# A change to a kernel

A Trainium2 kernel in raw Bass. Each change is traced through the code before it is run; then its result is given, and at the end why.

## The inputs

From the reference program:

~~~python
kernel_name = 'mk_flamingo_gated_d1_seqx_r4_5f5b74'
~~~

The reference program's inputs, by name, type and shape:

~~~text
x: float32 [4, 512, 512]
ctx_2048: float32 [4, 1024, 512]
g_xattn: float32 [1]
g_ffn: float32 [1]
L0_xattn_Wq: float32 [512, 512]
L0_xattn_bq: float32 [512]
L0_xattn_Wkv: float32 [512, 1024]
L0_xattn_bkv: float32 [1024]
L0_xattn_Wp: float32 [512, 512]
L0_xattn_bp: float32 [512]
L0_ffn_w1: float32 [2048, 512]
L0_ffn_b1: float32 [2048]
L0_ffn_ln_g: float32 [2048]
L0_ffn_ln_b: float32 [2048]
L0_ffn_w2: float32 [512, 2048]
L0_ffn_b2: float32 [512]
~~~

## The kernel

This version passes the check below. Parts that the changes do not touch are left out, as marked.

~~~python
from contextlib import ExitStack
import numpy as np
import concourse.bass as bass
from concourse import mybir
F32 = mybir.dt.float32
BF16 = mybir.dt.bfloat16
FP16 = mybir.dt.float16
U16 = mybir.dt.uint16
U8 = mybir.dt.uint8
ALU = mybir.AluOpType
ACT = mybir.ActivationFunctionType
AX_X = mybir.AxisListType.X
RADD = bass.bass_isa.ReduceOp.add
P = 128
C = 512
CT = C // P
H = 16
D = C // H
ROWS = 4 * 512
KEYS = 4 * 1024
QT = ROWS // P
KT = KEYS // P
INNER = 2048
IT = INNER // P
EPS = 1e-5
QK_SCALE = float(np.float32(1.0) / np.float32(np.sqrt(D)))
ROUND = 1.5 * 2.0 ** 23
UP16S = 1536.0
LOG255 = float(np.log(255.0))
UNITS = H * QT
WIDTHS = (1536, 1536, 1024)
STARTS = (0, 1536, 3072)
WIDEST = max(WIDTHS)
NCH = len(WIDTHS)
def ds(start, size):
    return bass.ds(start, size)
def after(eng, sem, value):
    if not isinstance(value, int) or value > 0:
        eng.wait_ge(sem, value)
def pipelined(eng, total, unroll, lag, step):
    for g in range(total + lag):
        step(g, g % unroll)
def live(g, total):
    return not isinstance(g, int) or 0 <= g < total
def unit_head(g):
    return g >> 4
def heads(ap):
    return ap.rearrange("p (h d) -> p h d", d=D)
def part(parts, a):
    return parts[:, a * CT:(a + 1) * CT, :].rearrange("p k c -> p (k c)")
def per_head(ap):
    return ap.unsqueeze(2).to_broadcast([P, H, D])
class Core:
    def __init__(self, nc, stack, stage):
        self.nc, self.stack, self.stage = nc, stack, stage
    def sb(self, name, shape, dt):
        return self.stack.enter_context(self.nc.sbuf_tensor(f"{self.stage}_{name}", shape, dt))
    def ps(self, name, shape, dt):
        return self.stack.enter_context(self.nc.psum_tensor(f"{self.stage}_{name}", shape, dt))
    def sem(self, name):
        return self.stack.enter_context(self.nc.semaphore(f"{self.stage}_{name}"))
# ... lines 62 to 78 left out
def project_queries(nc, t, kept, next_loads):
    with ExitStack() as stack:
# ... lines 81 to 83 left out
        X_BUFS = 4
# ... lines 85 to 132 left out
        QPER = 6
        W_LAG = 2
        def store_queries(eng, i, stored):
            eng.wait_ge(q_kept, (i + 1) * QT // 4)
            part = slice(i * ROWS // 4, (i + 1) * ROWS // 4)
            for g in range(H // 4):
                eng.dma_start(t["q_ints"][4 * g:4 * g + 4, :, part].rearrange("h d r -> (h d) r"),
                              q_stage[:, g, part]).then_inc(stored, 16)
# ... lines 141 to 143 left out
                def load_x(g, s):
                    after(sp, xn_ready, g - X_BUFS + 1)
                    sp.dma_start(x_in[s][:, :], x_tiles[:, ds(g, 1), :]).then_inc(x_loaded[s], 16)
                def load_pieces(g, s):
                    after(sp, w_summed, 2 * (g - 1))
                    for w in range(2):
                        sp.dma_start(w_in[w][s][:, :], w_pieces[w][:, ds(g, 1), :]).then_inc(w_loaded[s], 16)
# ... lines 151 to 220 left out
            def _(pool):
                pool.memset(kept["ident32"][:, :], 0.0).then_inc(ident_math, 1)
                pool.wait_ge(ident_math, 1)
                pool.affine_select(out=kept["ident32"][:, :], in_=kept["ident32"][:, :], compare_op=ALU.not_equal,
                                   fill=1.0, base=0, pattern=[[-1, P]], channel_multiplier=1).then_inc(ident_math, 1)
                pool.wait_ge(ident_math, 2)
                pool.tensor_copy(kept["identb"][:, :], kept["ident32"][:, :])
                pool.tensor_copy(kept["ident16"][:, :], kept["ident32"][:, :]).then_inc(const, 1)
                for i in range(3):
                    store_queries(pool, i, q_stored)
                pool.wait_ge(total_ready, 1)
                pool.partition_all_reduce(total_all[:, :], total[:, :], P, RADD).then_inc(total_all_ready, 1)
# ... lines 233 to 293 left out
HEAD_AREA = (KEYS + ROWS) // 2
def key_area(area):
    return area[:, 0:KEYS // 2].bitcast(BF16)
def head_views(area):
    return (key_area(area)[0:3 * D, :], area[:, KEYS // 2:HEAD_AREA].bitcast(BF16)[0:3 * D, :])
IN_BUFS = 4
BLOCK = 512
KEY_BLOCKS = KEYS // BLOCK
def values_area(kept):
    return kept["w1T"][:, :, :].rearrange("p k n -> p (k n)").bitcast(F32)
def value_ints_area(kept):
    return kept["w2T"][:, 0:IT // 2, :].rearrange("p k c -> p (k c)")
def ctx_chunk_area(kept, slot):
    first = IT // 2 + 2 * slot
    return kept["w2T"][:, first:first + 2, :].rearrange("p k c -> p (k c)").bitcast(F32)
def tile_and_piece(t, g):
    ctx_tiles = t["ctx_2048"].rearrange("b (i p) c -> p (b i) c", p=P)
    w1_pieces = t["L0_ffn_w1"].rearrange("(i p) c -> p i c", p=P)
    w2_pieces = t["L0_ffn_w2"].rearrange("(i p) (j c) -> p i j c", p=P, c=C)
    piece = w2_pieces[:, g // 8, g % 8 // 2, :] if g % 2 else w1_pieces[:, g // 2, :]
    return ctx_tiles[:, g, :], piece
def key_part(tile, a):
    return tile[:, :].rearrange("p (h a d) -> p h a d", a=CT, d=D)[:, :, a, :]
def project_keys_values(nc, t, kept, wk, bk, wv, bp, gates, weights_in, gates_in, ctx_in, ctx_loaded, w_in, w_loaded, k_first, q_first):
    with ExitStack() as stack:
        c = Core(nc, stack, "kv")
        PART_BUFS = 4
# ... lines 321 to 332 left out
        TERN_BUFS = 4
        tern = [c.sb(f"tern{i}", [P, C], BF16) for i in range(TERN_BUFS)]
        XB_BUFS = 4
# ... lines 336 to 366 left out
        NPER = 5
        K_STORES = 2
        PER_BLOCK = BLOCK // P
        STEPS = KT + 5
        XB_LOAD, XB_ADD, XB_STORE = 2, 4, 6
        x_tiles = t["x"].rearrange("b (i p) c -> p (b i) c", p=P)
        xb_tiles = t["xb"].rearrange("b (i p) c -> p (b i) c", p=P)
        def row_tile(g, first):
            i = (g - first) // 2
            return i if (g - first) % 2 == 0 and 0 <= i < QT else None
# ... lines 377 to 458 left out
                def round_weights(m):
                    n = m % IN_BUFS
                    act.wait_ge(w_loaded[n], 16 * (m // IN_BUFS + 1))
                    act.activation(w_in[n][:, :], w_in[n][:, :], ACT.Identity,
                                   bias=up_down[:, 0:1], scale=kept["w_scale"][:, m % 2:m % 2 + 1]).then_inc(w_upped, 1)
                    act.wait_ge(w_upped, m + 1)
                    after(act, tern_stored[m % TERN_BUFS], 16 * (m // TERN_BUFS))
                    act.activation(tern[m % TERN_BUFS][:, :], w_in[n][:, :], ACT.Sign, bias=up_down[:, 1:2]).then_inc(tern_ready, 1)
                def keep_values(j):
                    act.wait_ge(v_ready, j + 1)
                    act.activation(values[:, j * BLOCK:(j + 1) * BLOCK], ps_v[:, :], ACT.Identity,
                                   bias=kept["bv"][:, 0:1], scale=1.0).then_inc(v_kept, 1)
# ... lines 471 to 545 left out
                def largest_values(j):
                    dve.wait_ge(v_kept, j + 1)
                    dve.tensor_reduce(v_mag[:, j:j + 1], values[:, j * BLOCK:(j + 1) * BLOCK], AX_X, ALU.max,
                                      apply_absolute_value=True).then_inc(v_math, 1)
                def step(g):
                    if live(g - 1, KT):
                        r = (g - 1) % 2
                        done = NPER * (g - 1)
                        dve.wait_ge(k_ready, g)
                        after(dve, kq_ready, g - 2)
                        after(dve, kv_math, done)
                        dve.tensor_tensor(raw[r][:, :], ps_k[r][:, :], bk[:, :], ALU.add).then_inc(kv_math, 1)
                        dve.wait_ge(kv_math, done + 1)
                        dve.tensor_reduce(small[r][:, 0, :], heads(raw[r][:, :]), AX_X, ALU.max,
                                          apply_absolute_value=True).then_inc(kv_math, 1)
                        dve.wait_ge(kv_math, done + 2)
                        dve.tensor_scalar(small[r][:, 1, :], small[r][:, 0, :], 1.0 / 127.0, 1e-8, ALU.mult, ALU.max).then_inc(kv_math, 1)
                        dve.wait_ge(kv_math, done + 3)
                        dve.reciprocal(small[r][:, 2, :], small[r][:, 1, :]).then_inc(kv_math, 1)
                        dve.wait_ge(kv_math, done + 4)
                        dve.tensor_tensor(heads(norm[r][:, :]), heads(raw[r][:, :]), per_head(small[r][:, 2, :]), ALU.mult).then_inc(kv_math, 1)
                    n = g - 2
                    if live(n, KT):
                        dve.wait_ge(rounded, n + 1)
                        after(dve, rest_low_ready, 2 * n - 3)
                        dve.scalar_tensor_tensor(heads(kq[n % 2][:, :]), heads(norm[n % 2][:, :]), -ROUND, per_head(small[n % 2][:, 1, :]),
                                                 ALU.add, ALU.mult).then_inc(kq_ready, 1)
                    j = (g - 9) // PER_BLOCK
                    if g % PER_BLOCK == 1 and live(j, KEY_BLOCKS):
                        largest_values(j)
                for g in range(STEPS + 1):
                    step(g)
                dve.wait_ge(gates_ready, 1)
                dve.tensor_scalar(kept["w_part"][:, :], kept["w_step"][:, :], 1.0 / 127.0, None, ALU.mult).then_inc(gates_ready, 1)
                dve.wait_ge(gates_ready, 2)
                dve.tensor_scalar(kept["w2_step"][:, :], kept["w_part"][:, 1:2], kept["gate_tanh"][:, 1:2], None, ALU.mult)
                dve.wait_ge(v_math, KEY_BLOCKS)
                dve.tensor_reduce(v_largest[:, :], v_mag[:, :], AX_X, ALU.max).then_inc(v_math, 1)
                dve.wait_ge(v_math, KEY_BLOCKS + 1)
                dve.tensor_scalar(kept["sv"][:, 0:1], v_largest[:, :], 1.0 / 127.0, 1e-8, ALU.mult, ALU.max).then_inc(v_math, 1)
                dve.wait_ge(v_math, KEY_BLOCKS + 2)
                dve.reciprocal(kept["v_inv"][:, 0:1], kept["sv"][:, 0:1])
def flat(tensor):
    return tensor[:, :, :].rearrange("p a b -> p (a b)")
def by_tile(ap):
    return ap.rearrange("p (k q) -> p k q", q=P)
def attend_and_finish(nc, t, kept, o_sum, den, wp, bp, head_area, stored):
    with ExitStack() as stack:
        c = Core(nc, stack, "att")
        S_BUFS = 3
        R_BUFS = 2
        T_BUFS = 2
        C_BUFS = 4
        PIECES = 2
        HALF = KT // 2
        head_areas = [head_area, c.sb("head_area", [P, HEAD_AREA], F32)]
        k_head = [head_views(area)[0] for area in head_areas]
        q_head = [head_views(area)[1] for area in head_areas]
        v_head = [c.sb(f"v_head{i}", [P, KT * D], BF16) for i in range(2)]
        scaled = [c.sb(f"scaled{i}", [P, KEYS], F32) for i in range(S_BUFS)]
        pairs = [c.sb(f"pairs{i}", [P, KEYS // 2], U16) for i in range(R_BUFS)]
        pairsT = [c.sb(f"pairsT{i}", [P, HALF, P], U16) for i in range(T_BUFS)]
        probsT = [c.sb(f"probsT{i}", [P, KT, P], BF16) for i in range(C_BUFS)]
        low = [c.sb(f"low{i}", [P, NCH], F32) for i in range(S_BUFS)]
        values = values_area(kept)
        value_ints = value_ints_area(kept)
        RING = 4
        ctx_chunk = [ctx_chunk_area(kept, i) for i in range(RING)]
        v_largest = c.sb("v_largest", [P, 1], F32)
        round_up = c.sb("round_up", [P, 1], F32)
        low_row = c.sb("low_row", [P, 1], F32)
        bias_row = c.sb("bias_row", [P, S_BUFS], F32)
        scores = [c.ps(f"scores{i}", [P, WIDEST], F32) for i in range(2)]
        ps_o = c.ps("ps_o", [P, C], F32)
        ps_v = c.ps("ps_v", [P, BLOCK], F32)
        kq_loaded = [c.sem(f"kq_loaded{i}") for i in range(2)]
        v_turned = [c.sem(f"v_turned{i}") for i in range(2)]
        chunk_loaded = [c.sem(f"chunk_loaded{i}") for i in range(RING)]
        chunk_done = c.sem("chunk_done")
        block_kept = c.sem("block_kept")
        scale_math = c.sem("scale_math")
        const = c.sem("const")
        w_turned = c.sem("w_turned")
        scores_ready = c.sem("scores_ready")
        scaled_ready = c.sem("scaled_ready")
        v_upped = c.sem("v_upped")
        ints_ready = c.sem("ints_ready")
        low_ready = c.sem("low_ready")
        row_ready = c.sem("row_ready")
        pairs_ready = c.sem("pairs_ready")
        pairs_turned = [c.sem(f"pairs_turned{i}") for i in range(T_BUFS)]
        probs_ready = c.sem("probs_ready")
        pv_ready = c.sem("pv_ready")
        o_kept = c.sem("o_kept")
        K_AT, Q_AT = (1, 4, 7, 10), (2, 5, 8)
        KQ_LOADS = 16 * (len(K_AT) + len(Q_AT))
        K_PIECE = KEYS // len(K_AT)
        GROUP_UNITS, GROUPS = 4 * QT, CT
        BLOCK_UNITS, FIRST_CHUNK, LOAD_AHEAD = CT + 1, 4, 6
        QUARTER = KEYS // 4
        SCALE_AT, INTS_AT, TURN_AT = 46, 46, 9
        CHUNKS = KEY_BLOCKS * CT
        W1_AT, W2_HIGH_AT, W2_LOW_AT = 190, 222, 238
        C_LAG, V_FIRST = 2, 2
        V_LAG, O_LAG = 5, 4
        UNROLL = 2 * QT
        WP_AT, WP_SCALE = 196, (206, 208, 210, 212)
        EARLY_LOADS, EARLY_TILES = (242, 243), 4
        EARLY_PE = {(247, 0): (0, None), (248, 0): (0, 0), (248, 2): (0, 1), (249, 0): (0, 2), (249, 2): (0, 3),
                    (250, 2): (1, None), (252, 0): (1, 0), (252, 2): (1, 1), (253, 0): (1, 2), (253, 2): (1, 3)}
        def chunk_of(g):
            n = g % GROUP_UNITS - FIRST_CHUNK
            j, k = n // BLOCK_UNITS, n % BLOCK_UNITS
            group = g // GROUP_UNITS + 1
            return (group, j, k) if group < GROUPS and 0 <= j < KEY_BLOCKS and k < CT else None
        def chunk_index(group, j, k):
            return (group - 1) * CHUNKS + j * CT + k
        def block_index(group, j):
            return (group - 1) * KEY_BLOCKS + j
        PAIRS = QT // 2
        HALVES = 2
        FF_HALF = INNER // HALVES
        TURN_BUFS = 4
        ROW_BUFS = 4
        NINE = 9
        X_BUFS = 4
        power = c.sb("power", [P, 2], F32)
        inv_n = c.sb("inv_n", [P, 1], F32)
        ones = c.sb("ones", [P, P], BF16)
        less = c.sb("less", [P // 2, P], BF16)
        stats = c.sb("stats", [P, 2, 6], F32)
        mv = c.sb("mv", [P, QT, 2], F32)
        mean_less = c.sb("mean_less", [P, QT], F32)
        var = c.sb("var", [P, QT], F32)
        rstd_1 = c.sb("rstd_1", [P, QT], F32)
        row_1 = c.sb("row_1", [P, 5, QT], F32)
        step_1 = c.sb("step_1", [P, QT], F32)
        step_1_inv = c.sb("step_1_inv", [P, QT], F32)
        inv_rest = c.sb("inv_rest", [P, 2, 2], F32)
        inv_parts = [c.sb(f"inv_parts{i}", [P, 2, NINE], BF16) for i in range(2)]
        ints_1 = [c.sb(f"ints_1_{i}", [P, CT, P], BF16) for i in range(2)]
        inv_T = [c.sb(f"inv_T{i}", [NINE, P], BF16) for i in range(2)]
        h_sum = c.sb("h_sum", [P, QT], F32)
        mean_neg = c.sb("mean_neg", [P, QT], F32)
        dev = c.sb("dev", [P, QT], F32)
        dev_mean = c.sb("dev_mean", [P, QT], F32)
        rstd_2 = c.sb("rstd_2", [P, QT], F32)
        y_sq = c.sb("y_sq", [P, QT], F32)
        y_mean = c.sb("y_mean", [P, QT], F32)
        rms = c.sb("rms", [P, QT], F32)
        y_max = c.sb("y_max", [P, QT], F32)
        row_2 = c.sb("row_2", [P, 4, QT], F32)
        step_2 = c.sb("step_2", [P, QT], F32)
        x_loaded = [c.sem(f"x_loaded{i}") for i in range(X_BUFS)]
        b1_loaded = c.sem("b1_loaded")
        norm_loaded = c.sem("norm_loaded")
        b2_loaded = c.sem("b2_loaded")
        wp_loaded = c.sem("wp_loaded")
        p_step_ready = c.sem("p_step_ready")
        out_scaled = c.sem("out_scaled")
        fin_const = c.sem("fin_const")
        wp_ready = c.sem("wp_ready")
        gated_ready = c.sem("gated_ready")
        sums_ready = c.sem("sums_ready")
        sum_math = c.sem("sum_math")
        out_turned = c.sem("out_turned")
        out_kept = c.sem("out_kept")
        proj_ready = c.sem("proj_ready")
        x_ready = c.sem("x_ready")
        stats_ready = c.sem("stats_ready")
        mv_ready = c.sem("mv_ready")
        mean_less_ready = c.sem("mean_less_ready")
        var_ready = c.sem("var_ready")
        rstd_1_ready = c.sem("rstd_1_ready")
        centred_ready = c.sem("centred_ready")
        max_ready = c.sem("max_ready")
        row_1_math = c.sem("row_1_math")
        inv_math = c.sem("inv_math")
        parts_ready = c.sem("parts_ready")
        upped_1_ready = c.sem("upped_1_ready")
        ints_turned = c.sem("ints_turned")
        ints_kept = c.sem("ints_kept")
        xb2_ready = c.sem("xb2_ready")
        h_ready = c.sem("h_ready")
        silu_ready = c.sem("silu_ready")
        gelu_ready = c.sem("gelu_ready")
        mean_ready = c.sem("mean_ready")
        dev_ready = c.sem("dev_ready")
        dev_mean_ready = c.sem("dev_mean_ready")
        rstd_2_ready = c.sem("rstd_2_ready")
        u_ready = c.sem("u_ready")
        y_ready = c.sem("y_ready")
        y_sq_ready = c.sem("y_sq_ready")
        y_max_ready = c.sem("y_max_ready")
        y_mean_ready = c.sem("y_mean_ready")
        rms_ready = c.sem("rms_ready")
        row_2_math = c.sem("row_2_math")
        upped_2_ready = c.sem("upped_2_ready")
        ints_2_turned = [c.sem(f"ints_2_turned{i}") for i in range(TURN_BUFS)]
        out_ready = c.sem("out_ready")
        result_ready = c.sem("result_ready")
        PER_1, PER_2 = 6, 5
        early, late = head_areas
        x_in = [early[:, i * C:(i + 1) * C] for i in range(2)] + [scaled[1][:, i * C:(i + 1) * C] for i in range(2)]
        out_now = [early[:, (2 + i) * C:(3 + i) * C] for i in range(2)]
        outT = by_tile(early[:, 4 * C:5 * C])
        centred = [early[:, 5 * C:6 * C], v_head[0][:, :].bitcast(F32)]
        upped_1 = [bp[:, i * C // 2:(i + 1) * C // 2].bitcast(FP16) for i in range(2)]
        b1_rows = scaled[1][0:NINE, 2 * C:4 * C].bitcast(BF16)
        ln_b = scaled[1][:, KEYS // 2:KEYS]
        ln_g = late[:, 0:INNER]
        squares = late[:, INNER:HEAD_AREA].bitcast(BF16)
        rows = [scaled[n][:, i * INNER:(i + 1) * INNER] for n in (0, 2) for i in range(2)]
        upped_2 = [flat(probsT[0])[:, i * INNER:(i + 1) * INNER].bitcast(FP16) for i in range(2)]
        b2 = flat(probsT[1])[:, 0:2 * C].bitcast(F32)
        sum_hi = flat(probsT[3])[0:P // 2, 0:C]
        sum_parts = flat(probsT[3])[0:P // 2, C:2 * C]
        turned = [by_tile(pairs[i][:, :].bitcast(FP16)) for i in range(2)] + [by_tile(flat(pairsT[i]).bitcast(FP16)) for i in range(2)]
        gate_tanh, w_part, w2_step = kept["gate_tanh"], kept["w_part"], kept["w2_step"]
        ps_h = [scores[i][:, 0:FF_HALF] for i in range(2)]
        ps_in = by_tile(ps_v[:, :])
        ps_n = by_tile(scores[1][:, FF_HALF:WIDEST].bitcast(FP16))
        def mixed_bank(i):
            return ps_v[:, :] if i < 2 else scores[0][:, FF_HALF:WIDEST]
        x_tiles = t["xb"].rearrange("b (i p) c -> p (b i) c", p=P)
        out_tiles = t["out"].rearrange("b (i p) c -> p (b i) c", p=P)
        def slot(i):
            return o_sum[:, i * C:(i + 1) * C]
        def pair_of(r):
            return (2 * r, 2 * r + 1) if 0 <= r < PAIRS else ()
        def both(tensor, r):
            return tensor[:, 2 * r:2 * r + 2]
        with nc.Block() as block:
            @block.sync
            def _(sp):
                def load_head(h, at):
                    slot = h % 2
                    if at == K_AT[0]:
                        after(sp, scores_ready, (h - 1) * QT * NCH)
                    if at in K_AT:
                        rows = slice(K_AT.index(at) * K_PIECE, (K_AT.index(at) + 1) * K_PIECE)
                        sp.dma_start_transpose(key_area(head_areas[slot])[:, rows].rearrange("p (a q) -> p a q", a=1),
                                               t["k_rows"][rows, h * P:(h + 1) * P]).then_inc(kq_loaded[slot], 16)
                    if at in Q_AT:
                        part = Q_AT.index(at)
                        sp.dma_start(q_head[slot][part * D:(part + 1) * D, :], t["q_ints"][h, :, :]).then_inc(kq_loaded[slot], 16)
                def load_chunk(group, j, k):
                    n = chunk_index(group, j, k)
                    after(sp, chunk_done, n - RING + 1)
                    sp.dma_start(ctx_chunk[n % RING], t["ctx_T"][j, :, k, :]).then_inc(chunk_loaded[n % RING], 16)
                def turn_values(h):
                    sp.wait_ge(ints_ready, 4 * (h // 4 + 1))
                    after(sp, pv_ready, (h - 1) * QT)
                    sp.dma_start_transpose(v_head[h % 2][:, :].rearrange("p (k d) -> p k d", d=D),
                                           value_ints[h % 4 * D:(h % 4 + 1) * D, :]).then_inc(v_turned[h % 2], 16)
                def turn_weights(n, sem_of):
                    j, i = n // 2 % 4, n // 8
                    out = kept["w2T"][:, j * CT:(j + 1) * CT, i * P:(i + 1) * P] if n % 2 else kept["w1T"][:, :, n // 2 * P:(n // 2 + 1) * P]
                    sp.dma_start_transpose(out, t["terns"][n, :, :]).then_inc(sem_of, 16)
                def load_x(i):
                    if i < QT:
                        after(sp, x_ready, i - X_BUFS + 1)
                        sp.dma_start(x_in[i % X_BUFS], x_tiles[:, i, :]).then_inc(x_loaded[i % X_BUFS], 16)
                w2_high = [n for n in range(1, KT, 2) if n // 2 % 4 >= 2]
                w2_low = [n for n in range(1, KT, 2) if n // 2 % 4 < 2]
                for g in range(LOAD_AHEAD):
                    if chunk_of(g):
                        load_chunk(*chunk_of(g))
                for g in range(UNITS):
                    b = g % T_BUFS
                    after(sp, probs_ready, (g - T_BUFS + 1) * PIECES)
                    sp.wait_ge(pairs_ready, g + 1)
                    sp.dma_start_transpose(pairsT[b][:, :, :], pairs[g % R_BUFS][:, :]).then_inc(pairs_turned[b], 16)
                    if g == V_FIRST:
                        turn_values(0)
                    if g % QT == TURN_AT and g // QT + 1 < H:
                        turn_values(g // QT + 1)
                    if g + LOAD_AHEAD < UNITS and chunk_of(g + LOAD_AHEAD):
                        load_chunk(*chunk_of(g + LOAD_AHEAD))
                    if g >= W1_AT and (g - W1_AT) % 2 == 0 and (g - W1_AT) // 2 < QT:
                        turn_weights(g - W1_AT, w_turned)
                    if g >= W2_HIGH_AT and (g - W2_HIGH_AT) % 2 == 0 and (g - W2_HIGH_AT) // 2 < len(w2_high):
                        sp.wait_ge(chunk_done, (GROUPS - 1) * CHUNKS)
                        turn_weights(w2_high[(g - W2_HIGH_AT) // 2], w_turned)
                    if g >= W2_LOW_AT and (g - W2_LOW_AT) % 2 == 0 and (g - W2_LOW_AT) // 2 < len(w2_low):
                        sp.wait_ge(v_turned[(H - 1) % 2], 16 * H // 2)
                        turn_weights(w2_low[(g - W2_LOW_AT) // 2], w_turned)
                    if g == WP_AT:
                        sp.wait_ge(chunk_done, (GROUPS - 1) * CHUNKS)
                        sp.dma_start(wp[:, :, :], t["L0_xattn_Wp"].rearrange("(k p) n -> p k n", p=P)).then_inc(wp_loaded, 16)
                    if g in EARLY_LOADS:
                        sp.wait_ge(scores_ready, (UNITS - QT) * NCH)
                        load_x(EARLY_LOADS.index(g))
                    if g == UNITS - 3:
                        sp.dma_start(b1_rows, t["b1_rows"]).then_inc(b1_loaded, 16)
                        load_x(2)
                        load_x(3)
                        sp.dma_start(ln_b, t["L0_ffn_ln_b"].partition_broadcast(P)).then_inc(norm_loaded, 16)
                    if g // QT + 1 < H:
                        load_head(g // QT + 1, g % QT)
                sp.wait_ge(w_turned, 16 * KT)
                sp.wait_ge(pv_ready, UNITS - 4)
                sp.dma_start(ln_g, t["L0_ffn_ln_g"].partition_broadcast(P)).then_inc(norm_loaded, 16)
                for r in range(1, PAIRS + 3):
                    if r == 2:
                        sp.wait_ge(pv_ready, UNITS - 2)
                        sp.dma_start(b2, t["L0_ffn_b2"].partition_broadcast(P)).then_inc(b2_loaded, 16)
                        sp.wait_ge(probs_ready, UNITS * PIECES)
                        for b in range(T_BUFS):
                            sp.wait_ge(pairs_turned[b], 16 * UNITS // T_BUFS)
                    load_x(2 * r + 2)
                    for i in pair_of(r - 2):
                        sp.wait_ge(upped_2_ready, i + 1)
                        after(sp, out_ready, i - TURN_BUFS + 1)
                        sp.dma_start_transpose(turned[i % TURN_BUFS], upped_2[i % 2]).then_inc(ints_2_turned[i % TURN_BUFS], 16)
                    load_x(2 * r + 3)
                    for i in pair_of(r - 3):
                        sp.wait_ge(result_ready, i + 1)
                        sp.dma_start(out_tiles[:, i, :], slot(i)).then_inc(stored, 16)
                sp.wait_ge(stored, 16 * QT)
            @block.tensor
            def _(pe):
                def keep_clock(unit, slot, at, times):
                    spare = scores[unit % 2][:, WIDTHS[2]:WIDEST]
                    for _ in range(times):
                        pe.matmul(spare, q_head[slot][:, at:at + P], k_head[slot][:, 0:C], start=True, stop=True)
                def value_chunk(group, j, k):
                    n = chunk_index(group, j, k)
                    pe.wait_ge(chunk_loaded[n % RING], 16 * (n // RING + 1))
                    if k == 0:
                        after(pe, block_kept, block_index(group, j))
                    pe.matmul(ps_v[:, :], wp[:, k, group * P:(group + 1) * P], ctx_chunk[n % RING],
                              start=(k == 0), stop=(k == CT - 1)).then_inc(chunk_done, 1)
                def weigh(r):
                    h = r // QT
                    if r % QT == 0:
                        pe.wait_ge(v_turned[h % 2], 16 * (h // 2 + 1))
                    pe.wait_ge(probs_ready, r * PIECES + PIECES)
                    after(pe, o_kept, r)
                    for k in range(KT):
                        last = pe.matmul(ps_o[:, 0:D], probsT[r % C_BUFS][:, k, :],
                                         v_head[h % 2][:, k * D:(k + 1) * D], start=(k == 0), stop=(k == KT - 1))
                    last.then_inc(pv_ready, 1)
                def turn_out(i):
                    pe.wait_ge(out_scaled, i + 1)
                    after(pe, out_kept, i)
                    after(pe, x_ready, min(i, 2))
                    for k in range(CT):
                        last = pe.transpose(ps_in[:, k, :], out_now[i % 2][:, k * P:(k + 1) * P], kept["ident32"][:, :])
                    last.then_inc(out_turned, 1)
                def project(i, first=0, stop=CT):
                    if first == 0:
                        if i == 0:
                            pe.wait_ge(wp_ready, CT)
                        pe.wait_ge(out_kept, i + 1)
                        after(pe, x_ready, i)
                    for k in range(first, stop):
                        last = pe.matmul(mixed_bank(i), outT[:, k, :], wp[:, k, :], start=(k == 0), stop=(k == CT - 1))
                    if stop == CT:
                        last.then_inc(proj_ready, 1)
                def early_work(i, k):
                    if k is None:
                        turn_out(i)
                    else:
                        project(i, k, k + 1)
                def step(g, s):
                    slot, at = s // QT, (s % QT) * P
                    if live(g, UNITS) and s % QT == 0:
                        after(pe, kq_loaded[slot], ((g >> 5) + slot) * KQ_LOADS)
                    for j in range(NCH):
                        if live(g, UNITS):
                            buffer = scores[(s * NCH + j) % 2]
                            after(pe, scaled_ready, g * NCH + (j - 1))
                            for x in range(0, WIDTHS[j], 512):
# ... lines 920 to 938 left out
                def turn_ints(i):
                    pe.wait_ge(upped_1_ready, i + 1)
                    pe.wait_ge(parts_ready, i // 2 + 1)
                    after(pe, ints_kept, i)
                    for k in range(CT):
                        pe.transpose(ps_n[:, k, :], upped_1[i % 2][:, k * P:(k + 1) * P], kept["ident16"][:, :])
                    pe.transpose(ps_n[0:NINE, CT, :].bitcast(BF16), inv_parts[i // 2 % 2][:, i % 2, :],
                                 kept["identb"][:, :]).then_inc(ints_turned, 1)
# ... lines 947 to 959 left out
                def sum_weights():
                    pe.wait_ge(o_kept, UNITS)
                    for k in range(IT):
                        last = pe.matmul(ps_o[0:P // 2, :], ones[:, 0:P // 2], kept["w2T"][:, k, :], start=(k == 0), stop=(k == IT - 1))
                    last.then_inc(sums_ready, 1)
                def second_product(i):
                    pe.wait_ge(sum_math, 3)
                    pe.wait_ge(ints_2_turned[i % TURN_BUFS], 16 * (i // TURN_BUFS + 1))
                    after(pe, result_ready, i)
                    pe.matmul(ps_o[:, :], less[:, :], sum_parts, start=True, stop=False)
                    for k in range(IT):
                        last = pe.matmul(ps_o[:, :], turned[i % TURN_BUFS][:, k, :], kept["w2T"][:, k, :], start=False, stop=(k == IT - 1))
                    last.then_inc(out_ready, 1)
                pe.wait_ge(fin_const, 2)
                weigh(UNITS - 5)
                for i in pair_of(0):
                    turn_ints(i)
                for r in range(1, PAIRS + 3):
                    mixed, fed, done = pair_of(r), pair_of(r - 1), pair_of(r - 3)
                    for i in range(2):
                        if mixed:
                            turn_out(mixed[i])
                        if r == 1:
                            weigh(UNITS - 4 + 2 * i)
                        if fed:
                            first_product(fed[i])
                        if mixed:
                            project(mixed[i])
                        if r == 1:
                            weigh(UNITS - 3 + 2 * i)
                    if r == 2:
                        sum_weights()
                    for i in done:
                        second_product(i)
                    for i in mixed:
                        turn_ints(i)
            @block.scalar
            def _(act):
                def keep_values(group, j):
                    act.wait_ge(chunk_done, chunk_index(group, j, CT - 1) + 1)
                    if j == 0:
                        act.wait_ge(ints_ready, 4 * group)
                    act.activation(values[:, j * BLOCK:(j + 1) * BLOCK], ps_v[:, :], ACT.Identity,
                                   bias=kept["bv"][:, group:group + 1], scale=1.0).then_inc(block_kept, 1)
                def quantise_values(group, i):
                    cols = slice(i * QUARTER, (i + 1) * QUARTER)
                    if i == 0:
                        after(act, scale_math, 3 * group)
                        if group:
                            for slot in range(2):
                                act.wait_ge(v_turned[slot], 16 * 2 * group)
                    act.activation(values[:, cols], values[:, cols], ACT.Identity,
                                   bias=round_up[:, 0:1], scale=kept["v_inv"][:, group:group + 1]).then_inc(v_upped, 1)
                    act.wait_ge(v_upped, 4 * group + i + 1)
                    act.activation(value_ints[:, cols], values[:, cols], ACT.Copy, bias=-ROUND).then_inc(ints_ready, 1)
                def keep_heads(r):
                    act.wait_ge(pv_ready, r + 1)
                    act.copy(o_sum[:, (r % QT) * C + (r // QT) * D:(r % QT) * C + (r // QT + 1) * D],
                             ps_o[:, 0:D]).then_inc(o_kept, 1)
                def exponentials(g):
                    u = g % S_BUFS
                    act.wait_ge(row_ready, g + 1)
                    if live(g - R_BUFS, UNITS):
                        act.wait_ge(pairs_turned[g % T_BUFS], (g // T_BUFS) * 16)
                    act.activation(pairs[g % R_BUFS][:, :].bitcast(U8).rearrange("p (c two) -> p two c", two=2),
                                   scaled[u][:, :].rearrange("p (two c) -> p two c", two=2), ACT.Exp,
                                   bias=bias_row[:, u:u + 1], scale=-1.0, accum_out=den[:, g:g + 1]).then_inc(pairs_ready, 1)
                def scale_weights(k):
                    if k == 0:
                        act.wait_ge(wp_loaded, 16)
                        act.wait_ge(scale_math, 3 * (GROUPS - 1))
                    act.activation(wp[:, k, :], wp[:, k, :], ACT.Copy, scale=kept["sv"][:, k:k + 1]).then_inc(wp_ready, 1)
                def keep_out(i):
                    act.wait_ge(out_turned, i + 1)
                    after(act, proj_ready, i)
                    act.copy(outT, ps_in).then_inc(out_kept, 1)
                def silu(i):
                    if i == 0:
                        act.wait_ge(pairs_ready, UNITS)
                    after(act, upped_2_ready, i - ROW_BUFS + 1)
                    for half in range(HALVES):
                        act.wait_ge(h_ready, HALVES * i + half + 1)
                        act.activation(rows[i % ROW_BUFS][:, half * FF_HALF:(half + 1) * FF_HALF], ps_h[half], ACT.Silu,
                                       scale=step_1[:, i:i + 1]).then_inc(silu_ready, 1)
                def gelu(i):
                    act.wait_ge(silu_ready, HALVES * (i + 1))
                    act.activation(rows[i % ROW_BUFS], rows[i % ROW_BUFS], ACT.Gelu,
                                   accum_out=h_sum[:, i:i + 1]).then_inc(gelu_ready, 1)
                def deviate(i):
                    act.wait_ge(mean_ready, i + 1)
                    after(act, dev_ready if i % 2 else y_sq_ready, i)
                    act.activation(squares, rows[i % ROW_BUFS], ACT.Square, bias=mean_neg[:, i:i + 1],
                                   accum_out=dev[:, i:i + 1]).then_inc(dev_ready, 1)
                def square(i):
                    act.wait_ge(y_ready, i + 1)
                    if i % 2:
                        act.wait_ge(y_sq_ready, i)
                    act.activation(squares, rows[i % ROW_BUFS], ACT.Square, accum_out=y_sq[:, i:i + 1]).then_inc(y_sq_ready, 1)
                def centre(i):
                    act.wait_ge(mean_less_ready, i + 1)
                    after(act, upped_1_ready, i - 1)
                    act.activation(centred[i % 2], slot(i), ACT.Identity, bias=mean_less[:, i:i + 1], scale=1.0).then_inc(centred_ready, 1)
                def keep_ints(i):
                    act.wait_ge(ints_turned, i + 1)
                    after(act, h_ready, HALVES * (i - 1))
                    act.activation(ints_1[i % 2][:, :, :], ps_n[:, 0:CT, :], ACT.Copy, bias=-UP16S)
                    act.copy(inv_T[i % 2][:, :], ps_n[0:NINE, CT, :].bitcast(BF16)).then_inc(ints_kept, 1)
                act.wait_ge(const, 1)
                for g in range(UNITS):
                    if g < V_FIRST:
                        quantise_values(0, 2 * g)
                        quantise_values(0, 2 * g + 1)
                    if chunk_of(g) and chunk_of(g)[2] == CT - 1:
                        keep_values(*chunk_of(g)[0:2])
                    i = (g % GROUP_UNITS - INTS_AT) // 2
                    if g % 2 == 0 and 0 <= i < 4 and g // GROUP_UNITS + 1 < GROUPS:
                        quantise_values(g // GROUP_UNITS + 1, i)
                    if live(g - O_LAG, UNITS):
                        keep_heads(g - O_LAG)
                    if g in WP_SCALE:
                        scale_weights(WP_SCALE.index(g))
                    if g == 246:
                        keep_out(0)
                    if g == 250:
                        keep_out(1)
                    if g == 251:
                        centre(0)
                    if g == 254:
                        centre(1)
                    if g == UNITS - 1:
                        keep_ints(0)
                    exponentials(g)
                keep_ints(1)
                for r in range(1, PAIRS + 3):
                    mixed, fed, normed = pair_of(r), pair_of(r - 1), pair_of(r - 2)
                    if r == 1:
                        keep_heads(UNITS - 4)
                    if mixed:
                        keep_out(mixed[0])
                    if fed:
                        silu(fed[0])
                    if r == 1:
                        keep_heads(UNITS - 3)
                    for i in normed:
                        square(i)
                    if mixed:
                        keep_out(mixed[1])
                        centre(mixed[0])
                    if fed:
                        silu(fed[1])
                    if r == 1:
                        keep_heads(UNITS - 2)
                    for i in fed:
                        gelu(i)
                    if r == 1:
                        keep_heads(UNITS - 1)
                    if fed:
                        deviate(fed[0])
                    if mixed:
                        centre(mixed[1])
                    if fed:
                        deviate(fed[1])
                    for i in mixed:
                        keep_ints(i)
            @block.gpsimd
            def _(pool):
                def lowest(g):
                    u = g % S_BUFS
                    pool.wait_ge(scaled_ready, (g + 1) * NCH)
                    after(pool, row_ready, g)
                    pool.tensor_scalar(low_row[:, :], low[u][:, 0:1], low[u][:, 1:2], low[u][:, 2:3],
                                       ALU.min, ALU.min).then_inc(low_ready, 1)
                    pool.wait_ge(low_ready, g + 1)
                    pool.tensor_scalar(bias_row[:, u:u + 1], low_row[:, :], 1.0, LOG255, ALU.mult, ALU.add).then_inc(row_ready, 1)
                def unpack_half(g, parity):
                    b = g % T_BUFS
                    pool.wait_ge(pairs_turned[b], (g // T_BUFS + 1) * 16)
                    after(pool, pv_ready, g - C_BUFS + 1)
                    bytes_now = pairsT[b][:, :, :].rearrange("p k q -> p (k q)").bitcast(U8)
                    pool.tensor_copy(probsT[g % C_BUFS][:, parity * HALF:(parity + 1) * HALF, :].rearrange("p k q -> p (k q)"),
                                     bytes_now.rearrange("p (n two) -> p two n", two=2)[:, parity, :]).then_inc(probs_ready, 1)
                def unpack(g):
                    for parity in range(PIECES):
                        unpack_half(g, parity)
                def scale_out(i):
                    pool.wait_ge(p_step_ready, 2 if i < EARLY_TILES else 4)
                    pool.wait_ge(o_kept, min(UNITS - QT + i + 1, UNITS))
                    if i == 0:
                        pool.wait_ge(scores_ready, (UNITS - QT) * NCH)
                    after(pool, out_turned, i - 1)
                    pool.tensor_tensor(heads(out_now[i % 2]), heads(slot(i)), steps[:, :, i:i + 1].to_broadcast([P, H, D]),
                                       ALU.mult).then_inc(out_scaled, 1)
                def negate_mean(i):
                    pool.wait_ge(mv_ready, i + 1)
                    pool.tensor_scalar(mean_less[:, i:i + 1], mv[:, i, 0:1], -1.0, 0.0, ALU.mult, ALU.add).then_inc(mean_less_ready, 1)
                def invert_sd(r):
                    pool.tensor_scalar(both(var, r), mv[:, 2 * r:2 * r + 2, 1], 1.0 + EPS, EPS * EPS, ALU.mult, ALU.add).then_inc(var_ready, 1)
                    pool.wait_ge(var_ready, r + 1)
                    pool.tensor_tensor(both(rstd_1, r), both(var, r), power[:, :], ALU.pow).then_inc(rstd_1_ready, 1)
                def split_inverse(r):
                    parts = inv_parts[r % 2]
                    def third(a):
                        return parts[:, :, 3 * a:3 * a + 3]
                    whole = both(step_1_inv, r).unsqueeze(2)
                    rest = [inv_rest[:, a, :].unsqueeze(2) for a in range(2)]
                    done = 4 * r
                    pool.wait_ge(row_1_math, PER_1 * (r + 1))
                    after(pool, ints_turned, 2 * (r - 1))
                    pool.tensor_copy(third(0), whole.to_broadcast([P, 2, 3])).then_inc(inv_math, 1)
                    pool.wait_ge(inv_math, done + 1)
                    pool.tensor_tensor(rest[0], whole, parts[:, :, 0:1], ALU.subtract).then_inc(inv_math, 1)
                    pool.wait_ge(inv_math, done + 2)
                    pool.tensor_copy(third(1), rest[0].to_broadcast([P, 2, 3])).then_inc(inv_math, 1)
                    pool.wait_ge(inv_math, done + 3)
                    pool.tensor_tensor(rest[1], rest[0], parts[:, :, 3:4], ALU.subtract).then_inc(inv_math, 1)
                    pool.wait_ge(inv_math, done + 4)
                    pool.tensor_copy(third(2), rest[1].to_broadcast([P, 2, 3])).then_inc(parts_ready, 1)
                def add_bias_2(i):
                    pool.wait_ge(centred_ready, i + 1)
                    pool.tensor_tensor(slot(i), slot(i), b2, ALU.add).then_inc(xb2_ready, 1)
                def mean(i):
                    pool.wait_ge(gelu_ready, i + 1)
                    pool.tensor_tensor(mean_neg[:, i:i + 1], h_sum[:, i:i + 1], inv_n[:, :], ALU.mult).then_inc(mean_ready, 1)
                def invert_dev(r):
                    pool.wait_ge(dev_ready, 2 * r + 2)
                    pool.tensor_scalar(both(dev_mean, r), both(dev, r), 1.0 / INNER, EPS, ALU.mult, ALU.add).then_inc(dev_mean_ready, 1)
                    pool.wait_ge(dev_mean_ready, r + 1)
                    pool.tensor_tensor(both(rstd_2, r), both(dev_mean, r), power[:, :], ALU.pow).then_inc(rstd_2_ready, 1)
                def invert_rms(r):
                    pool.wait_ge(y_sq_ready, 2 * r + 2)
                    pool.tensor_scalar(both(y_mean, r), both(y_sq, r), 1.0 / INNER, EPS, ALU.mult, ALU.add).then_inc(y_mean_ready, 1)
                    pool.wait_ge(y_mean_ready, r + 1)
                    pool.tensor_tensor(both(rms, r), both(y_mean, r), power[:, :], ALU.pow).then_inc(rms_ready, 1)
# ... lines 1193 to 1197 left out
                for g in range(UNITS - 1):
                    lowest(g)
                    if live(g - C_LAG, UNITS):
                        unpack(g - C_LAG)
                    if g == 244:
                        scale_out(0)
# ... lines 1204 to 1251 left out
                def add_mixed(i):
                    dve.wait_ge(x_loaded[i % X_BUFS], 16 * (i // X_BUFS + 1))
                    dve.wait_ge(proj_ready, i + 1)
                    dve.scalar_tensor_tensor(slot(i), mixed_bank(i), gate_tanh[:, 0:1], x_in[i % X_BUFS],
                                             ALU.mult, ALU.add).then_inc(x_ready, 1)
                    dve.wait_ge(x_ready, i + 1)
                    dve.bn_stats(stats[:, i % 2, :], slot(i)).then_inc(stats_ready, 1)
                    dve.wait_ge(stats_ready, i + 1)
                    dve.bn_aggr(mv[:, i, :], stats[:, i % 2, :]).then_inc(mv_ready, 1)
                def largest(i):
                    dve.wait_ge(centred_ready, i + 1)
                    dve.tensor_reduce(row_1[:, 0, i:i + 1], centred[i % 2], AX_X, ALU.max,
                                      apply_absolute_value=True).then_inc(max_ready, 1)
# ... lines 1265 to 1279 left out
                def quantise_first(i):
                    after(dve, ints_turned, i - 1)
                    dve.tensor_scalar(upped_1[i % 2], centred[i % 2], row_1[:, 4, i:i + 1], UP16S,
                                      ALU.mult, ALU.add).then_inc(upped_1_ready, 1)
                def normalise(i):
                    row = rows[i % ROW_BUFS]
                    dve.wait_ge(dev_ready, i + 1)
                    dve.scalar_tensor_tensor(row, row, mean_neg[:, i:i + 1], ln_g, ALU.add, ALU.mult).then_inc(u_ready, 1)
                    dve.wait_ge(rstd_2_ready, i // 2 + 1)
                    dve.wait_ge(u_ready, i + 1)
                    dve.scalar_tensor_tensor(row, row, rstd_2[:, i:i + 1], ln_b, ALU.mult, ALU.add).then_inc(y_ready, 1)
                def largest_2(i):
                    dve.wait_ge(y_ready, i + 1)
                    dve.tensor_reduce(y_max[:, i:i + 1], rows[i % ROW_BUFS], AX_X, ALU.max,
                                      apply_absolute_value=True).then_inc(y_max_ready, 1)
# ... lines 1295 to 1308 left out
                def quantise_second(i):
                    if i >= 2:
                        dve.wait_ge(ints_2_turned[(i - 2) % TURN_BUFS], 16 * ((i - 2) // TURN_BUFS + 1))
                    dve.tensor_scalar(upped_2[i % 2], rows[i % ROW_BUFS], row_2[:, 3, i:i + 1], UP16S,
                                      ALU.mult, ALU.add).then_inc(upped_2_ready, 1)
                def result(i):
                    dve.wait_ge(xb2_ready, i + 1)
                    dve.wait_ge(out_ready, i + 1)
                    dve.scalar_tensor_tensor(slot(i), ps_o[:, :], step_2[:, i:i + 1], slot(i), ALU.mult, ALU.add).then_inc(result_ready, 1)
                def scale_group(group):
                    dve.wait_ge(block_kept, block_index(group + 1, 0))
                    dve.tensor_reduce(v_largest[:, :], values[:, :], AX_X, ALU.max,
                                      apply_absolute_value=True).then_inc(scale_math, 1)
                    dve.wait_ge(scale_math, 3 * (group - 1) + 1)
                    dve.tensor_scalar(kept["sv"][:, group:group + 1], v_largest[:, :], 1.0 / 127.0, 1e-8, ALU.mult, ALU.max).then_inc(scale_math, 1)
                    dve.wait_ge(scale_math, 3 * (group - 1) + 2)
                    dve.reciprocal(kept["v_inv"][:, group:group + 1], kept["sv"][:, group:group + 1]).then_inc(scale_math, 1)
                def invert_steps(first, stop):
                    steps = den[:, :].rearrange("p (h i) -> p h i", i=QT)[:, :, first:stop]
                    done = 0 if first == 0 else 2
                    dve.wait_ge(pairs_ready, UNITS - QT + stop)
                    dve.reciprocal(steps, steps).then_inc(p_step_ready, 1)
                    dve.wait_ge(p_step_ready, done + 1)
                    dve.tensor_scalar(steps, steps, 1e-8, None, ALU.max).then_inc(p_step_ready, 1)
# ... lines 1333 to 1388 left out
def gated_layer(nc, x, ctx_2048, g_xattn, g_ffn, L0_xattn_Wq, L0_xattn_bq, L0_xattn_Wkv, L0_xattn_bkv, L0_xattn_Wp, L0_xattn_bp,
                L0_ffn_w1, L0_ffn_b1, L0_ffn_ln_g, L0_ffn_ln_b, L0_ffn_w2, L0_ffn_b2, out):
    t = {
# ... lines 1392 to 1396 left out
        "k_rows": nc.dram_tensor("k_rows", (KEYS, H * P), BF16, kind="Internal").ap(),
        "q_ints": nc.dram_tensor("q_ints", (H, D, ROWS), BF16, kind="Internal").ap(),
        "b1_rows": nc.dram_tensor("b1_rows", (9, INNER), BF16, kind="Internal").ap(),
        "ctx_T": nc.dram_tensor("ctx_T", (KEY_BLOCKS, P, CT, BLOCK), F32, kind="Internal").ap(),
        "xb": nc.dram_tensor("xb", (4, 512, C), F32, kind="Internal").ap(),
        "terns": nc.dram_tensor("terns", (KT, P, C), BF16, kind="Internal").ap(),
# ... lines 1403 to 1441 left out
_INS = ["x", "ctx_2048", "g_xattn", "g_ffn", "L0_xattn_Wq", "L0_xattn_bq", "L0_xattn_Wkv", "L0_xattn_bkv", "L0_xattn_Wp", "L0_xattn_bp",
        "L0_ffn_w1", "L0_ffn_b1", "L0_ffn_ln_g", "L0_ffn_ln_b", "L0_ffn_w2", "L0_ffn_b2"]
_OUTS = [((4, 512, C), "float32")]
def kernel(**inputs):
# ... lines 1446 to 1451 left out
    for name in _INS:
        a = _np.ascontiguousarray(inputs[name])
        arrays[f"in_{name}_dram"] = a
        args.append(nc.dram_tensor(f"in_{name}_dram", a.shape, _mybir.dt.from_np(a.dtype), kind="ExternalInput").ap())
    for i, (shape, dtype) in enumerate(_OUTS):
        dt = _mybir.dt.from_np(_np.dtype(dtype))
        args.append(nc.dram_tensor(f"out_{i}_dram", shape, dt, kind="ExternalOutput").ap())
# ... lines 1459 to 1462 left out
~~~

## The check

Each version is built for the chip and then run in the instruction-level simulator with its race detector on. The run must end, and the outputs must be finite and agree with the reference within bounds. A version can fail by a data race, a semaphore race, a deadlock, NaN or inf, wrong values, a read of memory that it has not written, or a refusal by the build. The simulator fills memory that was never written with NaN and refuses most reads of bytes that still belong to an earlier tile. The race detector takes semaphore waits and drains, with what follows from them, as order. Queue order serves between TensorE's matmuls and transposes, except in the row-tile case below; on another engine it does not order a compute instruction's write after an earlier compute instruction's read, whatever the distance. It also counts as data races, when nothing orders them, two engines on one PSUM bank and 32-partition quadrant, reads included; two matmuls from different row tiles of one tiling mode into one bank and quadrant; and two Pool instructions in which different Q7 cores both read or both write the same 16 partitions, the cores being counted from each operand's start partition. A wait on an engine's compute instruction covers its earlier compute instructions. Most reads of SBUF or PSUM bytes last written under another tensor's name are refused, padding included.

## Change 1, to the kernel above

~~~diff
--- before.py
+++ after.py
@@ -646,7 +646,7 @@
         SCALE_AT, INTS_AT, TURN_AT = 46, 46, 9
         CHUNKS = KEY_BLOCKS * CT
         W1_AT, W2_HIGH_AT, W2_LOW_AT = 190, 222, 238
-        C_LAG, V_FIRST = 2, 2
+        C_LAG, V_FIRST = 2, 4
         V_LAG, O_LAG = 5, 4
         UNROLL = 2 * QT
         WP_AT, WP_SCALE = 196, (206, 208, 210, 212)
@@ -816,7 +816,7 @@
                     after(sp, probs_ready, (g - T_BUFS + 1) * PIECES)
                     sp.wait_ge(pairs_ready, g + 1)
                     sp.dma_start_transpose(pairsT[b][:, :, :], pairs[g % R_BUFS][:, :]).then_inc(pairs_turned[b], 16)
-                    if g == V_FIRST:
+                    if g == V_FIRST - 1:
                         turn_values(0)
                     if g % QT == TURN_AT and g // QT + 1 < H:
                         turn_values(g // QT + 1)
@@ -1066,9 +1066,6 @@
                     act.copy(inv_T[i % 2][:, :], ps_n[0:NINE, CT, :].bitcast(BF16)).then_inc(ints_kept, 1)
                 act.wait_ge(const, 1)
                 for g in range(UNITS):
-                    if g < V_FIRST:
-                        quantise_values(0, 2 * g)
-                        quantise_values(0, 2 * g + 1)
                     if chunk_of(g) and chunk_of(g)[2] == CT - 1:
                         keep_values(*chunk_of(g)[0:2])
                     i = (g % GROUP_UNITS - INTS_AT) // 2
@@ -1089,6 +1086,8 @@
                     if g == UNITS - 1:
                         keep_ints(0)
                     exponentials(g)
+                    if g < V_FIRST:
+                        quantise_values(0, g)
                 keep_ints(1)
                 for r in range(1, PAIRS + 3):
                     mixed, fed, normed = pair_of(r), pair_of(r - 1), pair_of(r - 2)
~~~

### Trace

1. The hunks in order.
 - Constants: `V_FIRST` goes from 2 to 4. It is used in the sync loop and in the scalar loop.
 - Sync queue: `turn_values(0)` moves from g == 2 to g == V_FIRST - 1 = 3, after that trip's pairs transpose.
 - Scalar loop, removal: two `quantise_values(0, ·)` calls per trip for g = 0, 1, placed before `exponentials(g)`.
 - Scalar loop, addition: one `quantise_values(0, g)` after `exponentials(g)` for g = 0..3. Touched: `values`, `value_ints`, `v_upped`, `ints_ready`, `v_turned`.

2. Counts on `v_upped` and `ints_ready`. `act.wait_ge(v_upped, 4 * group + i + 1)` with group 0 and i = 0, 1, 2, 3 waits for 1, 2, 3, 4, and each call increments once just before. Order of i is unchanged, so the waits stay exact. Group 1 starts at g = 46 with 5. No gap.

3. Does a `keep_values` now overwrite `values` before it is quantised? `chunk_of(g)`: n = g % 64 - 4, BLOCK_UNITS = 5, so for g = 4, n = 0 gives j = 0, k = 0. k == 3 is first met at g = 7, so `keep_values(1, 0)` is issued at g = 7. The last quantise is issued at g = 3, earlier on the same engine. The write to `values` follows `act.wait_ge(ints_ready, 4 * group)` = 4, which covers all four reads of `values`. Closed by that wait.

4. Does `scale_group(1)` on the vector engine conflict? It waits `block_kept` >= block_index(2, 0) = 8, and those blocks follow step 3's wait. It reads `values` and writes `v_inv` column 1, not column 0. No conflict.

5. Deadlock around `turn_values(0)`. Sync at g = 3 waits `pairs_ready` >= 4, issues the transpose, then waits `ints_ready` >= 4. Scalar reaches `quantise_values(0, 3)` after `exponentials(3)`. What does `exponentials(3)` need? `row_ready` >= 4 and, as 3 - 2 >= 0, `pairs_turned[1]` >= 16, which is the transpose of g = 1, issued on sync at g = 1. So scalar reaches its quantise without sync passing g = 3; `ints_ready` becomes 4 and sync goes on. Had the turn stayed at g = 2, scalar would still have needed only g = 1's transpose. No cycle here.

6. What else does sync at g = 3 hold up? `after(sp, probs_ready, (3-1)*2)` = 4 needs unpack of units 0 and 1, which gpsimd does after `lowest(2)` and `lowest(3)`. For `lowest(3)`: `scaled_ready` >= 12, depending on scaled buffer 0 being freed by `exponentials(0)`. All earlier than the turn. `load_chunk` at g = 3 has g + 6 = 9, where n = 5 and k = 0, j = 1: it is issued after `turn_values(0)`, chunk index 4, with `after(sp, chunk_done, 1)`. The pre-loop loads chunks for g = 4, 5; trips 0 and 1 load g = 6, 7. PE consumes chunk 0 near g = 4. Sync waiting for chunk 0 at g = 3 requires PE to reach about unit 4, whose scores need `scaled_ready`, and the scaling needs `pairs_ready` for the slot of unit 1. Scalar for g = 4 needs `pairs_turned[0]` of unit 2, issued at trip 2. No dependence on sync's later trip, and the same load existed at trip 3 before. Closed.

7. Who waits on `v_turned[0]`? `weigh(0)` with V_LAG = 5, seemingly at PE trip 5: `pe.wait_ge(v_turned[h % 2], 16)`. The call lies in left-out `step`. The turn is issued at sync trip 3, needing scalar trip 3. Scalar's `keep_heads(0)` sits at g = 4 (O_LAG 4), waiting `pv_ready` >= 1, that is after `quantise_values(0, 3)`. Scalar at g = 4 thus waits for PE's weigh(0), which waits for the turn from scalar g = 3: strictly earlier. If PE weighs at trip 5 after scoring unit 5, does that scoring need scalar g = 4? Scaling unit 5 reuses `scaled[2]`, freed by `exponentials(2)`; PE's own wait is for `scaled_ready`, unit 4 reusing `scaled[1]` from unit 1. Fine.

8. Does the vector engine's `v_inv` column 0 reach scalar? It is written in the earlier stage; the read merely moves later. `round_up` is covered by `act.wait_ge(const, 1)`, still before the loop.

9. `value_ints` aliasing: `w2T` first half, `values` in `w1T`. These are overwritten from W1_AT = 190 on; ctx chunks use rows 8 to 15 of `w2T`, while `value_ints` uses 0 to 7. Disjoint.

10. Could transposes from two streams meet? All `dma_start_transpose` calls remain on sync. The Trainium skill's DMA page warns only across streams; none is added.

11. `turn_values(0)` reads all four quarters for partitions 0:32, after `ints_ready` >= 4. Increments attach to the activations themselves, which the skill's PSUM page gives as completion. `turn_values(1)` at g = 9 also waits for 4.

12. Forecast: the change only spreads scalar work later, within its fences. The riskiest access is `keep_values(1, 0)` overwriting `values`, closed by `act.wait_ge(ints_ready, 4 * group)`. The remaining doubt is the hidden PE trip order. A pass is expected.

Verdict before the run: it passes the check (chance of passing: 88 in 100).

### Result

The version passed the check. It also gave the right result on a Trainium2 chip.

## Why change 1 passed

A near version deadlocked:

~~~text
DeadlockException: Deadlock detected!
simulate(): machine quiescent with 7 timeline(s) still parked — deadlock:
  Core 0: PE waits for SP, SP waits for ACT, ACT waits for PE.
  Core 0: PE is stuck at I-4504 (EventSemaphore, just before kernel.py:886): att_v_turned0 (Sem179) is 0 and must be >= 16. SP I-3172 (DmaTransposeAnt, kernel.py:799) would add 16, but comes 1 instruction after I-3170, where SP is stuck; 7 more instructions would add to it.
[cut]
~~~

From that version to this one:

~~~diff
--- before.py
+++ after.py
@@ -817,5 +817,5 @@
                     sp.wait_ge(pairs_ready, g + 1)
                     sp.dma_start_transpose(pairsT[b][:, :, :], pairs[g % R_BUFS][:, :]).then_inc(pairs_turned[b], 16)
-                    if g == V_FIRST:
+                    if g == V_FIRST - 1:
                         turn_values(0)
                     if g % QT == TURN_AT and g // QT + 1 < H:
~~~

The tight place is where sync issues `turn_values(0)` relative to the scalar engine's g = 4. There `keep_heads(0)` runs `act.wait_ge(pv_ready, r + 1)`, so `pv_ready` >= 1, ahead of `exponentials(4)`. `weigh(0)` can raise `pv_ready` only after `v_turned[0]` reaches 16.

`if g == V_FIRST - 1:` puts the turn in sync trip 3, behind `sp.wait_ge(pairs_ready, g + 1)` = 4 and `ints_ready` >= 4. Both come from scalar trips 0 to 3: `exponentials(3)`, then `quantise_values(0, 3)`. None of those trips calls `keep_heads`, since O_LAG is 4. Trip 3's `probs_ready` >= 4 needs `unpack(0)` and `unpack(1)`, for which `pv_ready` is not yet demanded. So no wait ahead of the turn needs PE's weighing.

With `if g == V_FIRST:` the turn came after trip 4's `pairs_ready` >= 5, that is after `exponentials(4)`. This is the message's cycle: PE waits for `att_v_turned0`, which is 0 and must be 16; SP waits for ACT; ACT waits for PE. SP's stuck wait at I-3170 is likely that `pairs_ready` wait, and ACT's likely the one in `keep_heads(0)`; the message shows neither semaphore. The rule comes from code and message: each queue halts at its wait, so an instruction that feeds a wait must not sit behind it.

The trace in hindsight. The forecast was right. Step 7 decided it: scalar g = 4 waits for `weigh(0)`, which waits for the turn fed by scalar g = 3, "strictly earlier". Step 5 supplied the other half, that sync trip 3 needs only scalar trip 3. Step 12 named `keep_values(1, 0)` as riskiest; the near version's run points instead at the turn's trip. Step 7's PE order rested on left-out `step`, and step 8's `v_inv` column on the earlier stage with no line quoted; the pass settles both for the simulator.

To carry over. When a DMA is moved to another trip of its queue, list the waits ahead of it in that trip and follow each to its engine. If that engine first waits on a consumer of the DMA, as at trip 4 here, the queues deadlock.
